# A change to a kernel

A Trainium2 kernel in raw Bass. Each change is traced through the code before it is run; then its result is given, and at the end why.

## The inputs

The reference program's inputs, by name, type and shape:

~~~text
x: float32 [3125, 48]
src: int32 [100000]
dst: int32 [100000]
edge_attr_40: float32 [100000, 40]
edge_type_8: int32 [100000]
edge_weight: float32 [100000]
edge_weight1: float32 [100000, 1]
node_type_119: int32 [3125]
node_vec: float32 [3125]
L0_gnn_Wq: float32 [4, 48, 48]
L0_gnn_gq: float32 [4, 48]
L0_gnn_bq: float32 [4, 48]
L0_gnn_Wk: float32 [4, 48, 48]
L0_gnn_gk: float32 [4, 48]
L0_gnn_bk: float32 [4, 48]
L0_gnn_Wm: float32 [4, 48, 48]
L0_gnn_Wu: float32 [4, 96, 48]
L0_gnn_go: float32 [4, 48]
L0_gnn_bo: float32 [4, 48]
L0_gnn_F1W: float32 [40, 48]
L0_gnn_F1b: float32 [48]
L0_gnn_F2W: float32 [48, 48]
L0_gnn_F2b: float32 [48]
L0_gnn_gn: float32 [48]
L0_gnn_bn: float32 [48]
L0_gnn_emb: float32 [119, 32]
L0_gnn_adapt: float32 [32, 32]
L3_gnn_weight1: float32 [8, 48, 48]
L3_gnn_weight2: float32 [8, 48, 48]
L3_gnn_bias1: float32 [48]
L3_gnn_bias2: float32 [48]
~~~

## The kernel

This version passes the check below. Parts that the changes do not touch are left out, as marked.

~~~python
import math
from contextlib import ExitStack
import numpy as np
import concourse.bass as bass
import concourse.mybir as mybir
F32 = mybir.dt.float32
BF16 = mybir.dt.bfloat16
F16 = mybir.dt.float16
I32 = mybir.dt.int32
ALU = mybir.AluOpType
ACT = mybir.ActivationFunctionType
X = mybir.AxisListType.X
P = 128
N = 3125
E = 100000
H = 48
# ... lines 17 to 19 left out
LAYERS = 4
NB = -(-N // P)
TAIL = N - (NB - 1) * P
EP = 125
ET = E // EP
PAIRS = NB * NB
G = 4
T = -(-(E // P + PAIRS + (G - 1) * NB) // (4 * G)) * (4 * G)
NG = T // G
# ... lines 29 to 34 left out
DW = 98
SW3 = 49
SPARE = 4 * G
T2 = -(-(E // P + NB) // (6 * G)) * (6 * G)
NG2 = T2 // G
WHERE = G
# ... lines 41 to 46 stand in the diff
    def __init__(self, engine, sem, base=0):
        self.engine, self.sem, self.base, self.n = engine, sem, base, 0
    def note(self, instruction):
        self.n += 1
        instruction.then_inc(self.sem, 1)
    def step(self, instruction):
        self.note(instruction)
        self.engine.wait_ge(self.sem, self.base + self.n)
def sort_edges(nc, mem, io):
    KT = 20
    RT = 8
# ... lines 58 to 60 left out
    RSLOTS = 4
    STEPS = 18
    READ = RT + 1
    FR = 12
    with ExitStack() as ctx:
        def sb(name, shape, dt):
            return ctx.enter_context(nc.sbuf_tensor(name, shape, dt))
        def ps(name, shape, dt=F32):
            return ctx.enter_context(nc.psum_tensor(name, shape, dt))
        def sem(name):
            return ctx.enter_context(nc.semaphore(name))
        sblk = sb("sblk", [EP, ET], F32)
# ... lines 73 to 80 left out
        def sb(name, shape, dt):
            return inner.enter_context(nc.sbuf_tensor(name, shape, dt))
# ... lines 83 to 97 left out
        tiles = sb("tiles", [NB, NB], F32)
        ends = sb("ends", [NB, NB], F32)
        rows = sb("rows", [NB, 1], F32)
        before = sb("before", [NB, 1], F32)
        base = sb("base", [NB, NB], F32)
        earlier = sb("earlier", [NB, NB], F32)
# ... lines 104 to 116 left out
        s_dve = sem("s_dve")
# ... lines 118 to 130 left out
        def inner_ps(name, shape, dt=F32):
            return inner.enter_context(nc.psum_tensor(name, shape, dt))
# ... lines 133 to 136 left out
        with nc.Block() as block:
            @block.sync
            def _(sp):
# ... lines 140 to 151 left out
                sp.wait_ge(s_filled, 16 * (T // FR) + 128)
# ... lines 153 to 218 left out
            def _(dve):
# ... lines 220 to 246 left out
                def one_hots(i, first=False):
                    for b in range(2):
                        if not first:
                            dve.wait_ge(s_cnt, 2 * i + b - 1)
                        cols = bass.ds(i * (2 * KT) + b * KT, KT)
                        iota = iota25[:].unsqueeze(1).to_broadcast([EP, KT, NB])
# ... lines 253 to 314 left out
                    ch.step(v.tensor_copy(mem["pair"][:, a:a + w], pair_ps[:, c, 0:w]))
                    ch.step(v.tensor_copy(mem["sblk_t"][:, a:a + w], sb_ps[:, c, 0:w]))
        inner.close()
        def sb(name, shape, dt):
            return ctx.enter_context(nc.sbuf_tensor(name, shape, dt))
# ... lines 320 to 324 left out
        same = sb("same", [EP, RT, EP], F32)
# ... lines 326 to 334 left out
        place = sb("place", [EP, RSLOTS, RT], I32)
# ... lines 336 to 365 left out
        with nc.Block() as block:
# ... lines 367 to 385 left out
            def _(pool):
                nc.gpsimd.memset(rec[:], 0.0).then_inc(s_zero, 1)
                nc.gpsimd.memset(hidden[:], 1.0).then_inc(s_zero, 1)
                with pool.Fori(0, RSTEPS // RSLOTS) as i:
                    for b in range(RSLOTS):
# ... lines 391 to 394 left out
                        pool.sem_inc(s_tick, 1)
# ... lines 396 to 402 left out
            def _(act):
                def evacuate(n, slot, first):
                    act.wait_ge(s_turned, n + 1)
                    nc.scalar.copy(ohbT[:, slot % 2, :, 0:EP], turned[slot % 2][:, :, 0:EP]).then_inc(s_evac, 1)
# ... lines 407 to 411 left out
                def silu(n, slot, first):
                    half = RT * EP // 2
# ... lines 414 to 421 left out
            def _(pe):
                def lists(n, slot, first):
# ... lines 424 to 427 left out
                    if past(n, 1):
                        pe.wait_ge(s_dve2, n * STEPS - (STEPS - READ))
# ... lines 430 to 434 left out
                def filters(n, slot, first):
                    pe.wait_ge(s_eat[slot], loaded(n, slot, 16, RSLOTS))
                    pe.sem_inc(s_tick, 1)
                    half = RT * EP // 2
# ... lines 439 to 441 left out
                def starts(n, slot, first):
                    pe.wait_ge(s_evac, n + 1)
                    pe.sem_inc(s_tick, 1)
# ... lines 445 to 461 left out
            def _(dve):
# ... lines 463 to 467 left out
                def hots(n, slot, first):
                    b = slot % 2
                    cols = bass.ds(n * RT, RT)
                    iota = iota25[:].unsqueeze(1).to_broadcast([EP, RT, NB])
                    v.tensor_tensor(ohc[:, b], dblk[:, cols].unsqueeze(2).to_broadcast([EP, RT, NB]), iota,
                                    ALU.is_equal)
                    v.tensor_copy(keyp[:, b], key[:, cols]).then_inc(s_hot, 1)
                    v.tensor_tensor(ohb[:, b], sblk[:, cols].unsqueeze(2).to_broadcast([EP, RT, NB]), iota,
                                    ALU.is_equal).then_inc(s_hot, 1)
                def ranks(n, slot, first):
                    b = slot % 2
                    ch = Chain(dve, s_dve2, n * STEPS)
                    cols = bass.ds(n * RT, RT)
                    if not first:
                        dve.wait_ge(s_scat[slot], loaded(n, slot, 16 * RT, RSLOTS) - 16 * RT)
                    v.tensor_copy(rec[:, slot, :, CW:GATES], meta[:, cols]).then_inc(s_meta, 1)
# ... lines 484 to 501 left out
                    dve.sem_inc(s_place, 1)
# ... lines 503 to 518 left out
def constants(nc, mem):
    with nc.sbuf_tensor("diff", [P, P], F32) as diff, nc.semaphore("s_diff") as s_diff, \
            nc.semaphore("s_made") as s_made, nc.Block() as block:
# ... lines 522 to 538 left out
def tile_tables(nc, mem):
    for name, shape, dt in (("where", [1, NG * WHERE], I32), ("spot", [1, T2], I32), ("goes_on", [P, NG], F32),
                            ("fresh", [P, NG], F32), ("last", [1, NB], I32)):
        mem[name] = nc.alloc_sbuf_tensor("m_" + name, shape, dt)
    with ExitStack() as ctx:
        def sb(name, shape, dt=F32):
            return ctx.enter_context(nc.sbuf_tensor(name, shape, dt))
        is_last = sb("is_last", [1, T])
        spare = sb("spare", [1, T])
        real = sb("real", [1, T])
        entry = sb("entry", [1, T])
        dblk = sb("dblk_t", [1, T])
        sblk = sb("sblk_c", [1, T])
        sums_at = sb("sums_at", [1, T2])
        bank = sb("bank", [1, T2])
        upto = sb("upto", [1, NB, NG])
        groups = sb("groups", [1, NB])
        s_iota = ctx.enter_context(nc.semaphore("s_iota"))
        s_tab = ctx.enter_context(nc.semaphore("s_tab"))
        pair = mem["pair"][0:1, :]
        where = mem["where"][:].rearrange("o (g k) -> o g k", k=WHERE)
        def by_group(row):
            return row[:].rearrange("o (g j) -> o g j", j=G)
# ... lines 562 to 568 stand in the diff
                v = nc.vector
                ch = Chain(dve, s_tab)
                ch.note(v.memset(mem["keep"][:, 0:1], 0.0))
                ch.note(v.tensor_tensor(mem["keep"][:, 1:T], mem["pair"][:, 1:T], mem["pair"][:, 0:T - 1],
                                        ALU.is_equal))
                ch.note(v.memset(is_last[:], 0.0))
                sblk_g = mem["sblk_t"][:].rearrange("p (g j) -> p g j", j=G)[:, :, 0]
                ch.note(v.memset(mem["goes_on"][:, 0:1], 0.0))
                ch.step(v.tensor_tensor(mem["goes_on"][:, 1:NG], sblk_g[:, 1:NG], sblk_g[:, 0:NG - 1], ALU.is_equal))
                ch.note(v.tensor_scalar(mem["fresh"][:], mem["goes_on"][:], 0.0, -2 * BIG, ALU.is_equal, ALU.mult))
                ch.step(v.tensor_tensor(upto[:], sblk_g[0:1].unsqueeze(1).to_broadcast([1, NB, NG]),
                                        mem["iota"][0:1, 0:NB].unsqueeze(2).to_broadcast([1, NB, NG]), ALU.is_le))
                ch.step(v.tensor_reduce(groups[:], upto[:], X, ALU.add))
                ch.step(v.tensor_scalar(mem["last"][:], groups[:], 1.0, None, ALU.subtract))
                ch.step(v.tensor_scalar(sblk[:], mem["sblk_t"][0:1, :], float(NB - 1), None, ALU.min))
# ... lines 584 to 590 stand in the diff
                ch.step(v.scalar_tensor_tensor(dblk[:], mem["sblk_t"][0:1, :], -float(NB), pair, ALU.mult, ALU.add))
                ch.step(v.tensor_scalar(where[:, :, 1:G], by_group(dblk)[:, :, 1:G], float(DW), None, ALU.mult))
                ch.step(v.tensor_scalar(sblk[:], sblk[:], float(SW3), None, ALU.mult))
                ch.step(v.scalar_tensor_tensor(where[:, :, 0], by_group(dblk)[:, :, 0], float(DW * FIRST),
                                               by_group(sblk)[:, :, 0], ALU.mult, ALU.add))
                blk2 = mem["blk2"][:]
                ch.step(v.tensor_scalar(blk2, blk2, float(NB - 1), None, ALU.min))
# ... lines 598 to 602 left out
def adjacency(nc, mem):
    SLOTS = 4
    with ExitStack() as ctx:
        room = Room(nc, ctx, "a_")
# ... lines 607 to 611 left out
        acc = room.sb("acc", [P, SLOTS * G, 2 * P])
        ptr = [room.ps(f"ptr{b}", [P, G, 2, P], BF16) for b in range(2)]
        sums = [room.ps(f"sums{b}", [P, G, 2 * P]) for b in range(2)]
        s_rec, s_oht, s_out = ([room.sem(f"{name}{b}") for b in range(SLOTS)] for name in ("s_rec", "s_oht", "s_out"))
        s_second = [room.sem(f"s_second{b}") for b in range(4)]
        s_hs, s_wide, s_hot, s_ptr, s_sums, s_turned, s_acc, s_init = (
            room.sem(n) for n in ("s_hs", "s_wide", "s_hot", "s_ptr", "s_sums", "s_turned", "s_acc", "s_init"))
        def store(engine, tiles):
# ... lines 620 to 631 stand in the diff
            def _(pool):
                for t in range(ET):
                    nc.gpsimd.indirect_dma_start(
                        out=mem["REC2"], out_offset=bass.IndirectOffsetOnAxis(ap=mem["place2"][:, t:t + 1], axis=0),
                        in_=mem["meta"][:, t, NORM - CW:META], in_offset=None).then_inc(s_second[t % 4], 16)
                for b in range(4):
                    pool.wait_ge(s_second[b], 16 * ET // 4)
            @block.sync
            def _(sp):
                in_turns(sp, [(store(sp, (0, 1, 2, 3)), 0)], SLOTS)
                for b in range(SLOTS):
                    sp.wait_ge(s_out[b], 16 * G * NG // SLOTS)
            @block.scalar
            def _(act):
# ... lines 646 to 649 left out
                def widen(n, b, first):
# ... lines 651 to 653 left out
                    nc.scalar.copy(hs_wide[:, b % 2], turned[:, b, :, 2]).then_inc(s_wide, 1)
                def store_turned(n, b, first):
# ... lines 656 to 658 left out
                    nc.scalar.copy(turned[:, b, :, 0:2], ptr[b % 2][:]).then_inc(s_turned, 1)
# ... lines 660 to 666 left out
            def _(pe):
# ... lines 668 to 675 left out
                def products(n, b, first):
                    pe.wait_ge(s_wide, n + 1)
                    if past(n, 2):
                        pe.wait_ge(s_acc, G * (n - 1))
                    for j in range(G):
                        nc.tensor.matmul(sums[b % 2][:, j, 0:P], turned[:, b, j, 2], hd[:, b, j], start=True, stop=True)
                        last = nc.tensor.matmul(sums[b % 2][:, j, P:2 * P], hs_wide[:, b % 2, j],
                                                hd_weighted[:, b % 2, j], start=True, stop=True)
                    last.then_inc(s_sums, 1)
                in_turns(pe, [(turn, 0), (products, 0)], SLOTS)
            @block.vector
            def _(dve):
# ... lines 688 to 706 left out
                        last = v.tensor_scalar(hd_weighted[:, b % 2, j], mem["iota"][:], column(b, j, DL),
                                               column(b, j, W), ALU.is_equal, ALU.mult)
                    last.then_inc(s_hot, 1)
                def add_up(j):
                    def stage(n, b, first):
                        if j == 0:
                            dve.wait_ge(s_sums, n + 1)
                            if not first:
                                dve.wait_ge(s_out[b], loaded(n, b, 16 * G, SLOTS) - 16 * G)
# ... lines 716 to 722 left out
                v.memset(acc[:, SLOTS * G - 1], 0.0).then_inc(s_init, 1)
# ... lines 724 to 726 left out
def scratch(nc):
    def dram(name, shape, dt=F32):
        return nc.dram_tensor(name, shape, dt, kind="Internal").ap()
    mem = {}
    mem["REC"] = dram("REC", [T * P, RW])
    mem["REC_G"] = mem["REC"].rearrange("(g p r) w -> g p (r w)", p=P, r=G)
    mem["REC2"] = dram("REC2", [T2 * P, META - 2])
# ... lines 734 to 740 stand in the diff
        mem[name] = nc.alloc_sbuf_tensor("m_" + name, shape, dt)
    return mem
def early(nc, ctx, mem, tiles):
    for name, shape, dt in tiles:
        mem[name] = ctx.enter_context(nc.sbuf_tensor("m_" + name, shape, dt, side="right"))
def numbers(mem, n, a, b):
    return mem["REC_G"][bass.ds(n, 1)].rearrange("g p (j w) -> p (g j) w", w=RW)[:, :, a:b]
class Room:
# ... lines 749 to 751 left out
    def sb(self, name, shape, dt=F32):
        return self.ctx.enter_context(self.nc.sbuf_tensor(self.prefix + name, shape, dt))
    def ps(self, name, shape, dt=F32):
        return self.ctx.enter_context(self.nc.psum_tensor(self.prefix + name, shape, dt))
    def sem(self, name):
        self.sems.append(self.nc.alloc_semaphore(self.prefix + name))
        return self.sems[-1]
# ... lines 759 to 761 left out
def in_turns(engine, stages, slots=2, count=NG):
# ... lines 763 to 778 left out
def laps(engine, stages, slots=12, count=NG):
# ... lines 780 to 806 left out
class NormScratch:
    def __init__(self, room):
# ... lines 809 to 811 left out
        self.root = room.sb("n_root", [P, NB])
        self.within = room.sb("n_within", [P, NB])
        self.s_var = room.sem("n_var_s")
        self.s_root = room.sem("n_root_s")
        self.count = 0
def norm(nc, dve, ch, sc, out, x, g=None, b=None):
# ... lines 818 to 832 left out
    dve.wait_ge(sc.s_root, sc.count)
# ... lines 834 to 840 left out
def norm_root(nc, act, sc, n):
    act.wait_ge(sc.s_var, n)
    nc.scalar.activation(sc.root[:], sc.var[:], ACT.Sqrt).then_inc(sc.s_root, 1)
# ... lines 844 to 850 left out
def turn_nodes(nc, pe, x, w, banks, s_turned, s_copied, ident):
    for q in range(-(-NB // 4)):
        if q >= 2:
            pe.wait_ge(s_copied, q - 1)
        for c in range(4 * q, min(4 * q + 4, NB)):
            last = nc.tensor.transpose(banks[q % 2][0:w, (c % 4) * P:(c % 4 + 1) * P], x[:, c], ident)
        last.then_inc(s_turned, 1)
def copy_turned(nc, act, xT, w, banks, s_turned, s_copied):
    for q in range(-(-NB // 4)):
        n = min(4, NB - 4 * q) * P
# ... lines 861 to 867 stand in the diff
                            ("nothing", [1, P], F32), ("zeros", [1, SPB * SW], F32)):
        mem[name] = nc.alloc_sbuf_tensor("m_" + name, shape, dt)
    for name, row in (("table_d", DW), ("table_s", SW3)):
# ... lines 871 to 877 stand in the diff
        ei = room.sb("ei", [P, NB, GD])
        eiT = room.sb("eiT", [GD, NB * P])
        gd = room.sb("gd", [P, NB, 81])
        rest = room.sb("rest", [P, NB, 81])
        adapt = room.sb("adapt", [GD, GD])
        clipped = room.sb("clipped", [P, NB])
        s_zero, s_z, s_x, s_w, s_ei = (room.sem(n) for n in ("s_zero", "s_z", "s_x", "s_w", "s_ei"))
        s_turned, s_copied, s_ej, s_dve, s_clip, s_log = (
            room.sem(n) for n in ("s_turned", "s_copied", "s_ej", "s_dve", "s_clip", "s_log"))
# ... lines 887 to 889 left out
        with nc.Block() as block:
            @block.sync
            def _(sp):
# ... lines 893 to 899 left out
                sp.dma_start(mem["x"][:, 0:NB - 1], io["x"][0:body].rearrange("(c p) f -> p c f", p=P)).then_inc(s_x, 16)
                sp.dma_start(mem["x"][0:TAIL, NB - 1], io["x"][body:N]).then_inc(s_x, 16)
                sp.dma_start(adapt[:], io["L0_gnn_adapt"]).then_inc(s_w, 16)
                k = 0
                for name in ("gn", "bn"):
                    sp.dma_start(mem["rows"][:, k], io["L0_gnn_" + name].partition_broadcast(P)).then_inc(s_w, 16)
# ... lines 906 to 911 left out
                sp.wait_ge(s_x, 32)
                sp.wait_ge(s_w, 16 * 11)
            @block.gpsimd
            def _(pool):
# ... lines 916 to 919 left out
                for c in range(NB):
                    nc.gpsimd.indirect_dma_start(
                        out=ei[:, c], out_offset=None, in_=io["L0_gnn_emb"],
                        in_offset=bass.IndirectOffsetOnAxis(ap=z[:, c:c + 1], axis=0)).then_inc(s_ei, 16)
# ... lines 924 to 930 left out
            def _(pe):
                pe.wait_ge(s_ei, 16 * NB)
                turn_nodes(nc, pe, ei, GD, banks, s_turned, s_copied, mem["ident"][:])
                pe.wait_ge(s_copied, QUADS)
# ... lines 935 to 940 left out
            def _(dve):
# ... lines 942 to 946 left out
                v.tensor_scalar(clipped[:], mem["mult"][:], 1.0, None, ALU.max).then_inc(s_clip, 1)
                dve.wait_ge(s_x, 32)
                ch.note(v.tensor_tensor(gd[:, :, 0:H], mem["x"][:], per_node(mem["mult"][:], H), ALU.mult))
                ch.note(v.tensor_copy(gd[:, :, 80], mem["mult"][:]))
# ... lines 951 to 958 left out
def load_places(nc, mem, n):
    _, values = nc.values_load_multi_w_load_instructions(
        mem["where"][0:1, bass.ds(n * WHERE, WHERE)], engines=[nc.tensor.engine], min_val=0,
        max_val=(NB - 1) * (DW * FIRST + SW3),
        skip_runtime_bounds_check_because="tile_tables works them out from blocks below NB")
    return values
def first_places(pe, mem, n, values):
    first = pe.snap(values[0] >> 11)
    at = [v.with_bounds(min_val=0, max_val=(NB - 1) * DW) for v in (first, *values[1:])]
# ... lines 968 to 978 left out
        for base in mem["table_s_at"]:
# ... lines 980 to 991 left out
        last = nc.tensor.matmul(out, hot, table[k][:, bass.ds(at, w)], start=(k == 0), stop=(k == 2))
    return last
def zero_sums(nc, mem, sums):
    for c in range(3):
        last = nc.tensor.matmul(sums[:, c, 0:SPB * SW], mem["nothing"][:], mem["zeros"][:], start=True, stop=False,
                                skip_group_check=True)
# ... lines 998 to 1004 left out
        ch.step(v.tensor_copy(mem["sums"][:, c * SPB:c * SPB + n], sums[:, c, 0:n * SW].rearrange(
            "p (c w) -> p c w", w=SW)))
def gate_pass(nc, mem):
    SLOTS = 12
    KEPT = 4
    with ExitStack() as ctx:
        room = Room(nc, ctx, "g_")
# ... lines 1012 to 1023 left out
        s_got, s_ej, s_cross, s_shift, s_scaled, s_gated, s_msg, s_rest, s_split, s_agg, s_part, s_dve = (
            room.sem(n) for n in ("s_got", "s_ej", "s_cross", "s_shift", "s_scaled", "s_gated", "s_msg", "s_rest",
                                  "s_split", "s_agg", "s_part", "s_dve"))
        got = [room.ps(f"got{b}", [P, G, 113]) for b in range(KEPT)]
        sums = [room.ps(f"sums{b}", [P, 512]) for b in range(2)]
        def upper(ap):
            return ap.bitcast(BF16).rearrange("p (w h) -> p w h", h=2)[:, :, 1]
        with nc.Block() as block:
            @block.sync
            def _(sp):
                def load(n, b, lap):
# ... lines 1035 to 1039 left out
                    sp.dma_start(hot[:, b].rearrange("p g k c -> p (g k c)"),
                                 mem["OHT"][bass.ds(n, 1)].rearrange("g p w -> p (g w)")).then_inc(s_in[b], 16)
                laps(sp, [(load, 0)], SLOTS)
            @block.scalar
            def _(act):
                def embeddings(n, b, lap):
# ... lines 1046 to 1050 left out
                    nc.scalar.copy(ejm[:, b % KEPT], got[b % KEPT][:, :, H:81]).then_inc(s_ej, 1)
# ... lines 1052 to 1057 left out
            def _(pe):
                at = {}
# ... lines 1060 to 1124 left out
def after_gate(nc, mem):
    with ExitStack() as ctx:
        room = Room(nc, ctx, "ag_")
        total = room.sb("total", [P, NB])
        s_dve = room.sem("s_dve")
        sc = NormScratch(room)
        with nc.Block() as block:
            @block.scalar
            def _(act):
                norm_root(nc, act, sc, 1)
            @block.vector
            def _(dve):
                v = nc.vector
                ch = Chain(dve, s_dve)
                ch.step(v.tensor_scalar(total[:], mem["sums"][:, :, H], 1e-8, None, ALU.max))
                ch.step(v.reciprocal(total[:], total[:]))
                ch.step(v.tensor_tensor(mem["h"][:], mem["sums"][:, :, 0:H], per_node(total[:], H), ALU.mult))
                ch.step(v.tensor_tensor(mem["h"][:], mem["h"][:], mem["x"][:], ALU.add))
                norm(nc, dve, ch, sc, mem["h"][:], mem["h"][:], mem["rows"][:, 0], mem["rows"][:, 1])
def attention_tables(nc, mem, io, layer):
    with ExitStack() as ctx:
        room = Room(nc, ctx, f"t{layer}_")
        hT = room.sb("hT", [H, NB * P])
        w = room.sb("w", [H, 2 * H])
        rows = room.sb("rows", [P, 4, H])
# ... lines 1150 to 1153 left out
        s_w, s_dve, s_turned, s_copied, s_qk = (room.sem(n) for n in ("s_w", "s_dve", "s_turned", "s_copied", "s_qk"))
# ... lines 1155 to 1197 left out
def attention_pass(nc, mem, layer):
    SLOTS = 12
    KEPT = 4
    with ExitStack() as ctx:
        room = Room(nc, ctx, f"s{layer}_")
# ... lines 1203 to 1219 left out
        s_rest, s_split, s_agg, s_part, s_dve, s_scale, s_exp = (
# ... lines 1221 to 1226 left out
        sums = room.ps("sums", [P, 512])
        def upper(ap):
            return ap.bitcast(BF16).rearrange("p (w h) -> p w h", h=2)[:, :, 1]
        with nc.Block() as block:
# ... lines 1231 to 1242 left out
            def _(pe):
                at = {}
# ... lines 1245 to 1325 left out
            def _(dve):
# ... lines 1327 to 1331 left out
                def products(n, b, lap):
                    dve.wait_ge(s_key, n + 1)
                    v.tensor_tensor(prod[:], key[:], gotq[b % 2], ALU.mult).then_inc(s_prod, 1)
# ... lines 1335 to 1375 left out
def add_groups(nc, dve, ch, mem, parts, carry):
# ... lines 1377 to 1379 left out
    dve.wait_ge(ch.sem, ch.base + ch.n)
    for c in range(NB):
        at = nc.vector.value_load(mem["last"][0:1, c:c + 1], min_val=0, max_val=NG - 1)
        ch.note(v.tensor_copy(mem["sums"][:, c], parts[:, :, bass.ds(at, 1)].rearrange("p w o -> p (w o)")))
    dve.wait_ge(ch.sem, ch.base + ch.n)
def update(nc, mem, io, layer):
    with ExitStack() as ctx:
        room = Room(nc, ctx, f"u{layer}_")
# ... lines 1388 to 1395 left out
        s_w, s_dve, s_turned, s_copied, s_turned2, s_copied2, s_mean, s_m, s_mc, s_z = (
            room.sem(n) for n in ("s_w", "s_dve", "s_turned", "s_copied", "s_turned2", "s_copied2", "s_mean", "s_m",
# ... lines 1398 to 1402 left out
        with nc.Block() as block:
            @block.sync
            def _(sp):
                sp.dma_start(wm[:], io["L0_gnn_Wm"][layer]).then_inc(s_w, 16)
                sp.dma_start(wu[:], io["L0_gnn_Wu"][layer].rearrange("(k p) n -> p k n", p=H)).then_inc(s_w, 16)
            @block.scalar
            def _(act):
                copy_turned(nc, act, hT, H, banks, s_turned, s_copied)
                copy_turned(nc, act, mT, H, banks, s_turned2, s_copied2)
                for q in range(QUADS):
                    n = min(4, NB - 4 * q) * P
                    act.wait_ge(s_m, q + 1)
                    nc.scalar.copy(aT[:, 4 * q * P:4 * q * P + n], mbank[q % 2][:, 0:n]).then_inc(s_mc, 1)
                norm_root(nc, act, sc, 1)
            @block.tensor
            def _(pe):
                turn_nodes(nc, pe, mem["h"], H, banks, s_turned, s_copied, mem["ident"][:])
                pe.wait_ge(s_copied, QUADS)
# ... lines 1421 to 1440 left out
                ch.step(v.tensor_scalar(den[:], mem["sums"][:, :, H], 1e-10, None, ALU.add))
                ch.step(v.reciprocal(den[:], den[:]))
                v.tensor_tensor(mean[:], mem["sums"][:, :, 0:H], per_node(den[:], H), ALU.mult).then_inc(s_mean, 1)
# ... lines 1444 to 1452 left out
def residual_norm(nc, mem, out, add, k):
    with ExitStack() as ctx:
        room = Room(nc, ctx, f"r{k}_")
        s_dve = room.sem("s_dve")
        sc = NormScratch(room)
        with nc.Block() as block:
            @block.scalar
            def _(act):
                norm_root(nc, act, sc, 1)
            @block.vector
            def _(dve):
                ch = Chain(dve, s_dve)
# ... lines 1465 to 1603 stand in the diff
def relation_nodes(nc, mem, io):
    with ExitStack() as ctx:
        room = Room(nc, ctx, "q_")
        xT = room.sb("xT", [H, NB * P])
        h1T = room.sb("h1T", [H, 2, NB * P])
# ... lines 1609 to 1612 left out
        s_w, s_turned, s_copied, s_h1, s_h1c, s_h2, s_h2c, s_out = (
            room.sem(n) for n in ("s_w", "s_turned", "s_copied", "s_h1", "s_h1c", "s_h2", "s_h2c", "s_out"))
        banks = [room.ps(f"bank{b}", [P, 512]) for b in range(2)]
        h2p = [room.ps(f"h2p{b}", [P, 3, 512]) for b in range(2)]
        with nc.Block() as block:
            @block.sync
            def _(sp):
# ... lines 1620 to 1623 left out
                sp.dma_start(mem["H2"].rearrange("(c p) w -> p c w", p=P), h2[:]).then_inc(s_out, 16)
                sp.wait_ge(s_out, 16)
# ... lines 1626 to 1639 left out
            def _(pe):
                turn_nodes(nc, pe, mem["x"], H, banks, s_turned, s_copied, mem["ident"][:])
                pe.wait_ge(s_copied, QUADS)
# ... lines 1643 to 1652 left out
                for r in range(RELS):
                    if r + 1 < RELS:
                        hidden(r + 1)
                    pe.wait_ge(s_h1c, (r + 1) * QUADS)
# ... lines 1657 to 1671 left out
def relation_pass(nc, mem):
    SLOTS = 6
    with ExitStack() as ctx:
        room = Room(nc, ctx, "l_")
        rec = room.sb("rec", [P, SLOTS, G, GATES - NORM])
        row = room.sb("row", [P, SLOTS, G, H])
# ... lines 1678 to 1681 left out
        s_msg, s_agg, s_dve, s_zero, s_tick = (room.sem(n) for n in ("s_msg", "s_agg", "s_dve", "s_zero", "s_tick"))
        sums = room.ps("sums", [P, 3, 512])
        table = mem["H2"].rearrange("n (r w) -> (n r) w", w=H)
        with nc.Block() as block:
            @block.sync
            def _(sp):
                def load(n, b, lap):
                    if past(n, SLOTS):
                        sp.wait_ge(s_msg, n - (SLOTS - 1))
                    sp.dma_start(rec[:, b], mem["REC2_G"][bass.ds(n, 1)].rearrange("g p (j w) -> p (g j) w", w=META - 2)).then_inc(s_in[b], 16)
                laps(sp, [(load, 0)], SLOTS, NG2)
            @block.gpsimd
            def _(pool):
                def rows(n, b, lap):
# ... lines 1696 to 1698 left out
                    pool.sem_inc(s_tick, 1)
# ... lines 1700 to 1707 left out
            def _(pe):
                def add(n, b, lap):
                    pe.wait_ge(s_msg, n + 1)
                    at = spots(nc, mem, n)
# ... lines 1712 to 1717 left out
            def _(dve):
# ... lines 1719 to 1721 left out
                def messages(n, b, lap):
# ... lines 1723 to 1726 left out
                    ch.note(v.tensor_tensor(oh[:, b], mem["iota"][:].unsqueeze(1).to_broadcast([P, G, P]),
                                            rec[:, b, :, DL - NORM:DL - NORM + 1].to_broadcast([P, G, P]), ALU.is_equal))
# ... lines 1729 to 1731 left out
                    dve.sem_inc(s_msg, 1)
# ... lines 1733 to 1736 left out
def finish(nc, mem, io, out):
    with ExitStack() as ctx:
        room = Room(nc, ctx, "f_")
        b2 = room.sb("b2", [P, H])
        result = room.sb("result", [P, NB, H])
        s_w, s_dve, s_done, s_out = (room.sem(n) for n in ("s_w", "s_dve", "s_done", "s_out"))
        sc = NormScratch(room)
        body = (NB - 1) * P
        with nc.Block() as block:
            @block.sync
            def _(sp):
                sp.dma_start(b2[:], io["L3_gnn_bias2"].partition_broadcast(P)).then_inc(s_w, 16)
                sp.wait_ge(s_done, 1)
                sp.dma_start(out[0:body].rearrange("(c p) f -> p c f", p=P), result[:, 0:NB - 1]).then_inc(s_out, 16)
                sp.dma_start(out[body:N], result[0:TAIL, NB - 1]).then_inc(s_out, 16)
                sp.wait_ge(s_out, 32)
# ... lines 1753 to 1756 left out
            def _(dve):
# ... lines 1758 to 1763 left out
                dve.sem_inc(s_done, 1)
def gnn_stack(nc, io, out):
    mem = scratch(nc)
    constants(nc, mem)
    with ExitStack() as ctx:
        early(nc, ctx, mem, (("pair", [P, T], F32), ("sblk_t", [P, T], F32), ("meta", [EP, ET, META], F32),
                             ("place2", [EP, ET], I32), ("blk2", [1, T2], F32)))
        sort_edges(nc, mem, io)
# ... lines 1772 to 1784 stand in the diff
    propagate(nc, mem, 1, 10, 0)
    residual_norm(nc, mem, mem["x"][:], mem["h"][:], 2)
    relation_nodes(nc, mem, io)
    relation_pass(nc, mem)
    finish(nc, mem, io, out)
INS = ("x", "src", "dst", "edge_attr_40", "edge_type_8", "edge_weight", "edge_weight1", "node_type_119", "node_vec",
# ... lines 1791 to 1793 left out
def kernel(**inputs):
# ... lines 1795 to 1797 left out
    arrays, io = {}, {}
    for name in INS:
        a = np.ascontiguousarray(inputs[name])
        arrays["in_" + name] = a
        io[name] = nc.dram_tensor("in_" + name, a.shape, mybir.dt.from_np(a.dtype), kind="ExternalInput").ap()
    turned = np.ascontiguousarray(arrays["in_edge_attr_40"].reshape(EP, ET, RBF).transpose(2, 1, 0))
    arrays["in_edge_attr_T"] = turned
    io["edge_attr_T"] = nc.dram_tensor("in_edge_attr_T", turned.shape, F32, kind="ExternalInput").ap()
# ... lines 1806 to 1809 left out
~~~

## The check

Each version is built for the chip and then run in the instruction-level simulator with its race detector on. The run must end, and the outputs must be finite and agree with the reference within bounds. A version can fail by a data race, a semaphore race, a deadlock, NaN or inf, wrong values, a read of memory that it has not written, or a refusal by the build. The simulator fills memory that was never written with NaN and refuses most reads of bytes that still belong to an earlier tile.

## Change 1, to the kernel above

~~~diff
--- before.py
+++ after.py
@@ -41,6 +41,7 @@
 FIRST = 2048
 SW = H + 1
 SPB = 10
+ROW = 2 * P * NB
 HOT = 3
 CAP = 60.0
 class Chain:
@@ -562,7 +563,7 @@
         with nc.Block() as block:
             @block.gpsimd
             def _(pool):
-                nc.gpsimd.iota(spare[:], [[0, T // SPARE], [1, SPARE]], base=PAIRS, channel_multiplier=0,
+                nc.gpsimd.iota(spare[:], [[0, T // SPARE], [1, SPARE]], base=NB * ROW, channel_multiplier=0,
                                allow_small_or_imprecise_dtypes=True).then_inc(s_iota, 1)
             @block.vector
             def _(dve):
@@ -584,7 +585,8 @@
                 ch.step(v.tensor_tensor(is_last[:, 0:T - 1], pair[:, 1:T], pair[:, 0:T - 1], ALU.not_equal))
                 ch.step(v.scalar_tensor_tensor(real[:], pair, float(PAIRS), is_last[:], ALU.is_lt, ALU.mult))
                 dve.wait_ge(s_iota, 1)
-                ch.step(v.tensor_tensor(entry[:], pair, spare[:], ALU.subtract))
+                ch.step(v.scalar_tensor_tensor(entry[:], sblk[:], float(ROW - NB), pair, ALU.mult, ALU.add))
+                ch.step(v.tensor_tensor(entry[:], entry[:], spare[:], ALU.subtract))
                 ch.step(v.tensor_tensor(entry[:], entry[:], real[:], ALU.mult))
                 ch.step(v.tensor_tensor(entry[:], entry[:], spare[:], ALU.add))
                 ch.step(v.tensor_copy(mem["entry"][:], entry[:]))
@@ -620,12 +622,13 @@
             def stage(n, b, first):
                 _, at = nc.values_load_multi_w_load_instructions(
                     mem["entry"][0:1, bass.ds(n * G + tiles[0], len(tiles))], engines=[engine.engine], min_val=0,
-                    max_val=PAIRS + SPARE - 1,
+                    max_val=NB * ROW + SPARE - 1,
                     skip_runtime_bounds_check_because="tile_tables takes them from pairs and spare places")
                 for k, j in enumerate(tiles):
                     engine.wait_ge(s_acc, n * G + (j + 1))
-                    engine.dma_start(mem["ADJ"][bass.ds(at[k], 1)].rearrange("a p c -> p (a c)"),
-                                     acc[:, b * G + j]).then_inc(s_out[b], 16)
+                    place = mem["ADJ"][bass.ds(at[k], ROW)].rearrange("(p h d) c -> p h d c", p=P, h=2)
+                    engine.dma_start(place[:, :, 0], acc[:, b * G + j].rearrange("p (h c) -> p h c", h=2)
+                                     ).then_inc(s_out[b], 16)
             return stage
         with nc.Block() as block:
             @block.gpsimd
@@ -734,7 +737,7 @@
     mem["REC2_G"] = mem["REC2"].rearrange("(g p r) w -> g p (r w)", p=P, r=G)
     mem["OHT"] = dram("OHT", [NG, P, G * HOT * P], BF16)
     mem["H2"] = dram("H2", [NB * P, RELS * H])
-    mem["ADJ"] = dram("ADJ", [PAIRS + SPARE, P, 2 * P])
+    mem["ADJ"] = dram("ADJ", [(NB + 2) * ROW, P])
     for name, shape, dt in (("ident_bf", [P, P], BF16), ("ident_hf", [P, P], F16), ("ident", [P, P], F32),
                             ("apart", [P, P], BF16), ("upper", [P, P], F32), ("lower", [P, P], F32),
                             ("iota", [P, P], F32), ("iota_bf", [P, P], BF16), ("cap", [P, G], F32)):
@@ -861,7 +864,7 @@
         act.wait_ge(s_turned, q + 1)
         nc.scalar.copy(xT[0:w, 4 * q * P:4 * q * P + n], banks[q % 2][0:w, 0:n]).then_inc(s_copied, 1)
 QUADS = -(-NB // 4)
-def start_nodes(nc, mem, io):
+def start_nodes(nc, mem, io, tables):
     for name, shape, dt in (("h", [P, NB, H], F32), ("x", [P, NB, H], F32), ("mult", [P, NB], F32),
                             ("logm", [P, NB], F32), ("sums", [P, NB, SW], F32),
                             ("rows", [P, 2 + 2 * LAYERS, H], F32),
@@ -871,7 +874,7 @@
         mem[name], mem[name + "_at"] = [], []
         for k in range(3):
             mem[name + "_at"].append(-(-nc.sbuf_base // 32) * 32)
-            mem[name].append(nc.alloc_sbuf_tensor(f"m_{name}{k}", [P, NB * row], BF16))
+            mem[name].append(tables.enter_context(nc.sbuf_tensor(f"m_{name}{k}", [P, NB * row], BF16)))
     with ExitStack() as ctx:
         room = Room(nc, ctx, "i_")
         z = room.sb("z", [P, NB], I32)
@@ -1465,139 +1468,177 @@
                 ch.step(nc.vector.tensor_tensor(mem["x"][:], mem["x"][:], add, ALU.add))
                 norm(nc, dve, ch, sc, out, mem["x"][:])
 def propagate(nc, mem, half, steps, degrees):
-    SLOTS = 5
-    TURNS = NB // SLOTS
+    SLOTS = 3
+    HELD = (3, 7, 11, 15, 19, 23, 24)
+    PASSING = [s for s in range(NB) if s not in HELD]
+    LAPS = len(PASSING) // SLOTS
+    SIDE = P // 2
+    EVEN, ODD = (NB + 1) // 2, NB // 2
+    FOURS = -(-EVEN // 4)
+    BACKS = -(-NB // SPB)
     rounds = steps + degrees
     with ExitStack() as ctx:
         room = Room(nc, ctx, f"p{half}_")
-        block_row = room.sb("row", [P, SLOTS, NB * P])
-        f = mem["h"]
-        feats = room.sb("feats", [P, SLOTS, H])
-        fT = room.sb("fT", [H, NB * P])
-        add = room.sb("add", [H, NB * P])
+        row = room.sb("row", [P, SLOTS, NB * P])
+        held = room.sb("held", [P, len(HELD), NB * P])
+        feats = room.sb("feats", [P, NB, SIDE])
+        fT = room.sb("fT", [P, EVEN * P])
+        add = room.sb("add", [P, EVEN * P])
         if degrees:
-            root = room.sb("root", [H, NB * P])
-            factor = room.sb("factor", [H, NB * P])
+            root = room.sb("root", [P, EVEN * P])
+            factor = room.sb("factor", [P, EVEN * P])
         s_row = [room.sem(f"s_row{u}") for u in range(SLOTS)]
-        s_used, s_f, s_feats, s_dve, s_deg, s_root, s_x, s_up, s_back = (
-            room.sem(n) for n in ("s_used", "s_f", "s_feats", "s_dve", "s_deg", "s_root", "s_x", "s_up", "s_back"))
+        s_held = [room.sem(f"s_held{r}") for r in range(len(HELD))]
+        s_used, s_f, s_dve, s_deg, s_root, s_x, s_up, s_back, s_sum = (
+            room.sem(n) for n in ("s_used", "s_f", "s_dve", "s_deg", "s_root", "s_x", "s_up", "s_back", "s_sum"))
         s_tick = room.sem("s_tick")
-        acc = room.ps("acc", [P, QUADS, 512])
-        rows = mem["ADJ"][0:PAIRS].rearrange("(s d) p c -> s p d c", d=NB)
-        def quad(q):
-            n = min(4, NB - 4 * q)
-            return 4 * q, n, slice(4 * q * P, (4 * q + n) * P)
+        acc = room.ps("acc", [P, FOURS, 512])
+        back = room.ps("back", [P, BACKS, 512])
+        rows = mem["ADJ"][0:NB * ROW].rearrange("(s p h d) c -> s p h (d c)", s=NB, p=P, h=2)
+        def blocks(q, odd):
+            return range(4 * q, min(4 * q + 4, ODD if odd else EVEN))
+        def four(q):
+            n = len(blocks(q, 0)) * P
+            return slice(0, P if len(blocks(q, 1)) else SIDE), slice(q * 512, q * 512 + n), n
         with nc.Block() as block:
             @block.sync
             def _(sp):
                 with sp.Fori(0, rounds) as k:
-                    with sp.Fori(0, TURNS) as i:
-                        for u in range(SLOTS):
-                            sp.wait_ge(s_used, k * NB + i * SLOTS + u + 1)
-                            sp.dma_start(block_row[:, u].rearrange("p (d c) -> p d c", c=P),
-                                         rows[bass.ds(i * SLOTS + u, 1), :, :, half * P:(half + 1) * P].rearrange(
-                                             "s p d c -> p (s d) c")).then_inc(s_row[u], 16)
+                    for m, s in enumerate(PASSING):
+                        sp.wait_ge(s_used, k * len(PASSING) + m + 1)
+                        sp.dma_start(row[:, m % SLOTS], rows[s, :, half]).then_inc(s_row[m % SLOTS], 16)
             @block.tensor
             def _(pe):
-                for q in range(QUADS):
-                    at, n, _cols = quad(q)
-                    for c in range(n):
-                        last = nc.tensor.transpose(acc[0:H, q, c * P:(c + 1) * P], mem["x"][:, at + c],
-                                                   mem["ident"][:])
-                    last.then_inc(s_x, 1)
+                for odd in range(2):
+                    for q in range(FOURS):
+                        for c in blocks(q, odd):
+                            last = nc.tensor.matmul(acc[odd * SIDE:odd * SIDE + H, q, (c % 4) * P:(c % 4 + 1) * P],
+                                                    mem["x"][:, 2 * c + odd], mem["ident"][:], start=True, stop=True)
+                        if blocks(q, odd):
+                            last.then_inc(s_x, 1)
                 pe.sem_inc(s_used, SLOTS)
-                def products(k, i, first):
-                    for u in range(SLOTS):
-                        pe.wait_ge(s_row[u], k * (16 * TURNS) + i * 16 + 16)
-                        pe.wait_ge(s_feats, k * NB + i * SLOTS + u + 1)
-                        for q in range(QUADS):
-                            _at, n, cols = quad(q)
-                            last = nc.tensor.matmul(acc[0:H, q, 0:n * P], feats[:, u], block_row[:, u, cols],
-                                                    start=first and u == 0, stop=False, skip_group_check=True)
+                def products(k, s):
+                    if s in HELD:
+                        source = held[:, HELD.index(s)]
+                        pe.wait_ge(s_held[HELD.index(s)], 16)
+                    else:
+                        m = PASSING.index(s)
+                        source = row[:, m % SLOTS]
+                        pe.wait_ge(s_row[m % SLOTS], k * (16 * LAPS) + 16 * (m // SLOTS) + 16)
+                    if s % SPB == 0:
+                        pe.wait_ge(s_f, k * BACKS + s // SPB + 1)
+                    for q in range(FOURS):
+                        for odd in range(2):
+                            n = len(blocks(q, odd))
+                            if n:
+                                at = (8 * q + odd) * P
+                                last = nc.tensor.matmul(
+                                    acc[odd * SIDE:(odd + 1) * SIDE, q, 0:n * P].rearrange("w (c e) -> w c e", e=P),
+                                    feats[:, s],
+                                    source.rearrange("p (c e) -> p c e", e=P)[:, 8 * q + odd:8 * q + odd + 2 * n - 1:2],
+                                    start=s == 0, stop=False, skip_group_check=True)
+                    if s not in HELD:
                         last.then_inc(s_used, 1)
+                    elif s == NB - 1:
+                        last.then_inc(s_sum, 1)
                 with pe.Fori(0, rounds) as k:
-                    pe.wait_ge(s_f, k * QUADS + QUADS)
-                    products(k, 0, True)
-                    with pe.Fori(1, TURNS) as i:
-                        products(k, i, False)
-                    for q in range(QUADS):
-                        pe.wait_ge(s_up, k * QUADS + q + 1)
+                    for s in range(NB):
+                        products(k, s)
+                    for g in range(BACKS):
+                        own = range(g * SPB, min((g + 1) * SPB, NB))
+                        pe.wait_ge(s_up, k * FOURS + own[-1] // 8 + 1)
                         pe.sem_inc(s_tick, 1)
-                        at, n, _cols = quad(q)
-                        for c in range(n):
-                            last = nc.tensor.transpose(acc[:, q, c * H:(c + 1) * H],
-                                                       fT[:, (at + c) * P:(at + c + 1) * P], mem["ident"][0:H, 0:H])
+                        for c in own:
+                            at = (c % 2) * SIDE
+                            last = nc.tensor.transpose(back[:, g, (c % SPB) * H:(c % SPB + 1) * H],
+                                                       fT[at:at + H, (c // 2) * P:(c // 2 + 1) * P],
+                                                       mem["ident"][at:at + H, at:at + H])
                         last.then_inc(s_back, 1)
             @block.scalar
             def _(act):
-                def hand_over(k):
-                    act.wait_ge(s_f, k * QUADS + QUADS)
-                    with act.Fori(0, TURNS) as i:
-                        for u in range(SLOTS):
-                            act.wait_ge(s_used, k * NB + i * SLOTS + u + 1)
-                            nc.scalar.copy(feats[:, u], f[:, bass.ds(i * SLOTS + u, 1)].rearrange("p s w -> p (s w)")
-                                           ).then_inc(s_feats, 1)
+                for r, s in enumerate(HELD):
+                    act.dma_start(held[:, r], rows[s, :, half]).then_inc(s_held[r], 16)
                 def take_back(k):
-                    for q in range(QUADS):
-                        act.wait_ge(s_back, k * QUADS + q + 1)
-                        at, n, _cols = quad(q)
-                        nc.scalar.copy(f[:, at:at + n], acc[:, q, 0:n * H].rearrange("p (c w) -> p c w", w=H)
-                                       ).then_inc(s_f, 1)
+                    for g in range(BACKS):
+                        n = min(SPB, NB - g * SPB)
+                        act.wait_ge(s_back, k * BACKS + g + 1)
+                        nc.scalar.copy(feats[:, g * SPB:g * SPB + n, 0:H],
+                                       back[:, g, 0:n * H].rearrange("p (c w) -> p c w", w=H)).then_inc(s_f, 1)
                 if degrees:
-                    hand_over(0)
                     act.wait_ge(s_deg, 1)
                     nc.scalar.activation(root[:], factor[:], ACT.Sqrt).then_inc(s_root, 1)
                     take_back(0)
                 with act.Fori(degrees, rounds) as k:
-                    hand_over(k)
                     take_back(k)
+                act.wait_ge(s_f, (rounds + 1) * BACKS)
+                nc.scalar.copy(mem["h"][:], feats[:, :, 0:H])
             @block.vector
             def _(dve):
                 v = nc.vector
                 ch = Chain(dve, s_dve)
-                for q in range(QUADS):
-                    _at, n, cols = quad(q)
-                    dve.wait_ge(s_x, q + 1)
-                    if degrees:
-                        ch.note(v.tensor_copy(add[:, cols], acc[0:H, q, 0:n * P]))
-                    else:
-                        ch.note(v.tensor_scalar(add[:, cols], acc[0:H, q, 0:n * P], 0.1, None, ALU.mult))
+                ch.note(v.memset(feats[:], 0.0))
+                ch.note(v.memset(add[:], 0.0))
+                ch.step(v.memset(fT[:], 0.0))
                 if degrees:
-                    ch.step(v.memset(f[:], 1.0))
+                    ch.note(v.memset(factor[:], 1.0))
+                    ch.step(v.memset(feats[:, :, 0:H], 1.0))
                 else:
-                    ch.step(v.tensor_copy(f[:], mem["x"][:]))
-                dve.sem_inc(s_f, QUADS)
+                    ch.step(v.tensor_copy(feats[:, :, 0:H], mem["x"][:]))
+                for odd in range(2):
+                    for q in range(FOURS):
+                        n = len(blocks(q, odd)) * P
+                        if n:
+                            dve.wait_ge(s_x, odd * FOURS + q + 1)
+                            out = add[odd * SIDE:odd * SIDE + H, q * 512:q * 512 + n]
+                            got = acc[odd * SIDE:odd * SIDE + H, q, 0:n]
+                            if degrees:
+                                ch.note(v.tensor_copy(out, got))
+                            else:
+                                ch.note(v.tensor_scalar(out, got, 0.1, None, ALU.mult))
+                dve.wait_ge(s_dve, ch.n)
+                dve.sem_inc(s_f, BACKS)
                 if degrees:
-                    dve.wait_ge(s_used, SLOTS + NB)
-                    for q in range(QUADS):
-                        _at, n, cols = quad(q)
-                        ch.step(v.tensor_scalar(factor[:, cols], acc[0:H, q, 0:n * P], 1.0, None, ALU.add))
+                    dve.wait_ge(s_sum, 1)
+                    for q in range(FOURS):
+                        own, cols, n = four(q)
+                        ch.note(v.tensor_scalar(factor[own, cols], acc[own, q, 0:n], 1.0, None, ALU.add))
+                    dve.wait_ge(s_dve, ch.n)
                     dve.sem_inc(s_deg, 1)
                     dve.wait_ge(s_root, 1)
                     ch.step(v.reciprocal(factor[:], root[:]))
                     ch.step(v.tensor_tensor(fT[:], add[:], factor[:], ALU.mult))
-                    dve.sem_inc(s_up, QUADS)
+                    dve.sem_inc(s_up, FOURS)
                     ch.note(v.tensor_scalar(add[:], fT[:], 0.8, None, ALU.mult))
                     ch.step(v.scalar_tensor_tensor(factor[:], factor[:], 0.2, factor[:], ALU.mult, ALU.mult))
                 fixed = ch.n
                 def step(k, last=False):
-                    STEPS = QUADS + 2 if degrees else 0
-                    ch = Chain(dve, s_dve, k * STEPS + fixed)
-                    dve.wait_ge(s_used, k * NB + SLOTS + (degrees + 1) * NB)
-                    for q in range(QUADS):
-                        _at, n, cols = quad(q)
-                        if degrees:
-                            ch.note(v.tensor_tensor(fT[:, cols], acc[0:H, q, 0:n * P], fT[:, cols], ALU.add))
-                        else:
-                            v.scalar_tensor_tensor(fT[:, cols], acc[0:H, q, 0:n * P], 0.9, add[:, cols],
+                    dve.wait_ge(s_sum, k + degrees + 1)
+                    if not degrees:
+                        for q in range(FOURS):
+                            own, cols, n = four(q)
+                            v.scalar_tensor_tensor(fT[own, cols], acc[own, q, 0:n], 0.9, add[own, cols],
                                                    ALU.mult, ALU.add).then_inc(s_up, 1)
-                    if degrees:
-                        dve.wait_ge(s_dve, k * STEPS + fixed + QUADS)
-                        ch.step(v.tensor_tensor(fT[:], fT[:], factor[:], ALU.mult))
-                        ch.step(v.tensor_tensor(fT[:], fT[:], add[:], ALU.add))
-                        if last:
-                            ch.step(v.tensor_tensor(fT[:], fT[:], root[:], ALU.mult))
-                        dve.sem_inc(s_up, QUADS)
+                        return
+                    ch = Chain(dve, s_dve, k * (2 * FOURS) + fixed)
+                    for pair in ((0, 1), (2, 3)):
+                        done = ch.n
+                        for q in pair:
+                            own, cols, n = four(q)
+                            ch.note(v.tensor_tensor(fT[own, cols], acc[own, q, 0:n], fT[own, cols], ALU.add))
+                        for q in pair:
+                            own, cols, n = four(q)
+                            dve.wait_ge(s_dve, ch.base + (done + q % 2 + 1))
+                            ch.note(v.tensor_tensor(fT[own, cols], fT[own, cols], factor[own, cols], ALU.mult))
+                        for q in pair:
+                            own, cols, n = four(q)
+                            dve.wait_ge(s_dve, ch.base + (done + q % 2 + 3))
+                            if last:
+                                ch.step(v.tensor_tensor(fT[own, cols], fT[own, cols], add[own, cols], ALU.add))
+                                v.tensor_tensor(fT[own, cols], fT[own, cols], root[own, cols], ALU.mult
+                                                ).then_inc(s_up, 1)
+                            else:
+                                v.tensor_tensor(fT[own, cols], fT[own, cols], add[own, cols], ALU.add
+                                                ).then_inc(s_up, 1)
                 with dve.Fori(0, steps - 1) as k:
                     step(k)
                 step(steps - 1, last=True)
@@ -1772,13 +1813,14 @@
         early(nc, ctx, mem, (("keep", [P, T], F32), ("entry", [1, T], I32)))
         tile_tables(nc, mem)
         adjacency(nc, mem)
-    start_nodes(nc, mem, io)
-    gate_pass(nc, mem)
-    after_gate(nc, mem)
-    for layer in range(LAYERS):
-        attention_tables(nc, mem, io, layer)
-        attention_pass(nc, mem, layer)
-        update(nc, mem, io, layer)
+    with ExitStack() as tables:
+        start_nodes(nc, mem, io, tables)
+        gate_pass(nc, mem)
+        after_gate(nc, mem)
+        for layer in range(LAYERS):
+            attention_tables(nc, mem, io, layer)
+            attention_pass(nc, mem, layer)
+            update(nc, mem, io, layer)
     residual_norm(nc, mem, mem["x"][:], mem["h"][:], 0)
     propagate(nc, mem, 0, 5, 1)
     residual_norm(nc, mem, mem["x"][:], mem["h"][:], 1)
~~~

### Trace

1. Hunks in order.
- Constant `ROW = 2*P*NB` = 6400.
- `tile_tables`: the iota base moves to 160000, and `entry` is built from `sblk` and `pair`.
- `adjacency.store`: new bound, a ROW-long window into ADJ, and a `[P, 2, P]` store.
- `scratch`: ADJ becomes `[27*6400, 128]`.
- `start_nodes`: the `table_*` tensors move onto an ExitStack.
- `propagate` is rewritten: 3 streaming slots, 7 held rows, `feats`, `fT`/`add` folded over two partition halves, PSUM `acc` and `back`, new `s_held` and `s_sum`.
- `gnn_stack`: wraps the layers in `tables`.

2. Sizes. NB=25, EVEN=13, ODD=12, FOURS=4, BACKS=3, PASSING=18, LAPS=6. T: 781+625+75=1481, rounded up to 1488; NG=372.

3. `entry`. Is `sblk` still the unscaled block? `sblk` comes from the `float(NB - 1)` min, stepped earlier; the `float(SW3)` multiply stands later. Real entries are s*6375 + s*25 + d = 6400s+d, at most 153624, exact in fp32. The subtract, multiply and add of `spare` are each stepped, so non-real tiles give 160000..160015.

4. The store. `(p h d) c` over 6400 rows gives d=25, and `place[:, :, 0]` is row at+50p+25h. Source and target are both `[128, 2, 128]`. For a real pair the row is 6400s+50p+25h+d, which is exactly what `"(s p h d) c -> s p h (d c)"` reads. The last window ends at 160015+6400=166415, below 172800. Spare offsets up to 15 are below 25, so distinct spares never share a row. The same spare recurs after 16 tiles, in the same acc slot, whose refill waits on `s_out[b]`. Row order across DMAs does not matter, and SP's closing `s_out` waits cover all of them.

5. Are all 25 d of a row written? Coverage of the 625 pairs is decided by the sort, which is not printed in full; the set of real pairs stored is unchanged by the diff.

6. `tables`. Nothing is allocated permanently after it inside `start_nodes`, and the stack closes before the propagations, which name no table. The first read by the passes is inside the `with`.

7. Space in propagate, half 0: row 38400, held 89600, feats 6400, fT, add, root and factor 4*6656=26624; together 161024. Lasting tensors printed: about 19.1 KB (`h`, `x`, `sums`, `rows` and so on), 3.1 KB of constants, 12.3 KB of tables. The total is about 195.5 KB against about 208 KiB. PSUM: 4+3=7 banks of 8.

8. Row streaming. `s_used` starts at 3. Load L waits for L+1, so L-2 rows are consumed, including row L-3 of the same slot (18 is a multiple of 3). L=0,1,2 pass at once; L=3 needs one product; round 1, m=0 needs 19, so 16 consumed, including L=15. PE waits `k*96 + 16*(m//3) + 16`: m=17 in round 0 gives 96, round 1 m=0 gives 112. One DMA per semaphore is in flight. Held rows have one semaphore each, with 16 reached once.

9. Product shapes. For q=0 even the source slice is 0:7:2, four blocks; odd is 1:8:2. For q=2 odd it is 17:24:2. For q=3 even it is 24:25:2, one block, and odd is empty. `feats[:, s]` is 64 wide, so outputs fill partitions 0-63 and 64-127.

10. Do two `start` matmuls in one bank clear each other? The Trainium skill's PSUM page makes the cleared region bank × 32-partition quadrants written. The even tile owns quadrants 0-1 and the odd one 2-3, so both groups accumulate. These are column tiles, which that page allows in one bank at the same time.

11. Unwritten bytes. `feats` is memset whole, then columns 0:48 filled, so columns 48-63 stay zero and acc rows 48-63 and 112-127 become zero. `factor` is memset to 1.0, `add` and `fT` to 0. For q=3 `four` gives only partitions 0:64; `root` and `reciprocal` then see 1.0 elsewhere. No NaN source appears.

12. Start-up. `s_x` gets 4 increments for even, 3 for odd; DVE waits 1..4 then 5..7. PE may write `acc[64:112, q]` while DVE reads `acc[0:48, q]`. Is that a bank conflict? Quadrants 2-3 against 0-1 run clean by the same PSUM page, and no byte overlaps. The first product waits `s_f`, raised after `dve.wait_ge(s_dve, ch.n)`, so it cannot overwrite the copies.

13. Round handshakes. `s_sum` rises on s=24, q=3, which is in HELD, so the `elif` is reached. Step k waits k+degrees+1: 1 for half 1, 2 for half 0. PE matmuls complete in order, so the earlier transposes have read `fT` before DVE rewrites it. `s_up` waits: g=0 ends at block 9, needing 2; g=1 at 19, needing 3; g=2 at 24, needing 4. With degrees, the first round gets 4 by `sem_inc`, and steps add 4 each in q order.

14. `s_f`: round 0 needs 1,2,3 from DVE; round 1 needs 4,5,6 from ACT. ACT overwrites `feats` only after `s_back`, behind all products of that round. PE rewrites `back[g]` only after the waits at s=0,10,20 saw all three copies. The closing wait is 3*(rounds+1): 18 and 33, both reached; then ACT fills `mem["h"]`.

15. DVE chain in `step`, base `k*8 + fixed`: adds 1,2, multiplies waiting 1 and 2, counting 3,4, last adds waiting 3,4; the second pair 5..8. Eight counts match `2*FOURS`. In the last step the two `ch.step`s shift `done` to 6, and the waits 7..10 follow it. The arithmetic (acc+fT)*factor+add, then root, matches the removed code.

16. Transposes back. Odd blocks read `fT[64:112]` with `ident[64:112, 64:112]`, both starting at 64, legal and a true identity. Columns reach 480 of 512. But c even and c odd use row groups 0 and 64, and write one bank `back[:, g]` with no wait between. Is it a conflict? The Trainium skill's PSUM page says different row tiles may not access one bank at once, and that the chip raises a collision. The outputs are disjoint columns, issued in order by one engine; whether the simulator models two PE tiles overlapping is not stated. This remains open.

17. Removed waits: `s_feats` and `hand_over` guarded a feats ring that no longer exists; `s_f` now guards the full copy.

18. Forecast: counts, layouts and space close, so a pass is likelier. The riskiest new access is the alternating row-tile transposes into `back`; only PE's program order and disjoint columns cover them, so a bank conflict is the leading way to fail, ahead of a bank-level complaint in step 12.

Verdict before the run: it passes the check (chance of passing: 68 in 100).

### Result

The version failed with a data race.

~~~text
PsumBankConflict: PSUM bank conflict (core 0): PE WRITE(p0_back) and the earlier PE WRITE(p0_back) both use PSUM bank 4, partitions 0-31, and nothing orders them: the earlier instruction is PE instruction #95931 and engine PE is only synchronized with PE instructions through #95930. PSUM collision: two Tensor Engine matmuls from different row tiles (stationary operands at SBUF partitions 0 and 64, tiling mode 64x128) write the same PSUM bank quadrant (partitions 0-127 and 0-127) without ordering. The PE array runs different row tiles of one tiling mode concurrently; on trn2 this is NRT error 1004 (PSUM_COLLISION) at 4 or more fp32 columns per matmul and silently wrong sums at 1-2 columns.
Prior Instruction I-37904 :  PE Matmult out=[dt.float32@p0_back_set:[[1536, 128], [1, 48]]] in=[dt.float32@m_ident_set:[[128, 48], [1, 48]], dt.float32@p0_fT_set:[[1664, 48], [1, 128]]] start_tensor_calc=True stop_tensor_calc=True is_transpose=True tile_size=(64, 128) tile_position=(0, 0) 
Current Instruction I-37905 :  PE Matmult out=[dt.float32@p0_back_set+48:[[1536, 128], [1, 48]]] in=[dt.float32@m_ident_set+8256:[[128, 48], [1, 48]], dt.float32@p0_fT_set+106496:[[1664, 48], [1, 128]]] start_tensor_calc=True stop_tensor_calc=True is_transpose=True tile_size=(64, 128) tile_position=(64, 0) 
~~~

## Trying a fix

Step 16 of the trace found this fault. In `p0_back`, bank 4, I-37904 takes `fT` from partition 0 and I-37905 from 64, both 64x128 row tiles, unordered. A repair can supply a wait, or one row tile; full-height operands give the latter without new counts.

~~~diff
--- before.py
+++ after.py
@@ -1551,7 +1551,7 @@
                         for c in own:
                             at = (c % 2) * SIDE
-                            last = nc.tensor.transpose(back[:, g, (c % SPB) * H:(c % SPB + 1) * H],
-                                                       fT[at:at + H, (c // 2) * P:(c // 2 + 1) * P],
-                                                       mem["ident"][at:at + H, at:at + H])
+                            last = nc.tensor.matmul(back[:, g, (c % SPB) * H:(c % SPB + 1) * H],
+                                                    fT[:, (c // 2) * P:(c // 2 + 1) * P],
+                                                    mem["ident"][:, at:at + H], start=True, stop=True)
                         last.then_inc(s_back, 1)
             @block.scalar
~~~

Every operand now starts at partition 0 and spans 128 rows, so one row tile writes `back`. Columns 0:48 or 64:112 of `ident` select the wanted half; every other row of `fT` is finite, and block 24's missing partner stays zero. The existing `s_up` counts cover both halves, since each column quad is written together. Space and counts stay. The remaining risk is a later fault that the first stop hid, or a rounding difference from a plain matmul. Chance of passing: 86 in 100.

The patched version passed the check.

The run confirms that reading both halves of `fT` at full height removes the unordered row tiles, and that the zero and finite rows beside the selected ones do no harm in the simulator; the patched version was not run on a chip. This cures the fault without an added wait. The folded layout and every count stay; given up are the transpose form and the separate half-height row tiles.

## Why change 1 failed

The Trainium skill's PSUM page decides the case: different row tiles may not access one PSUM bank at the same time, and software must order them. Disjoint columns do not help. Before the change, `fT` had only the `H` partitions from 0 up, so all back-transposes shared one row tile.

A chip would be harmed (not run here): the page measured error 1004 at four or more fp32 columns, and these matmuls write 48.

The trace in hindsight. Step 16 reached the exact lines and quoted the right rule, then left the matter open because "whether the simulator models two PE tiles overlapping is not stated". It noted disjoint columns and in-order issue, which step 18 took as cover. Neither closes it: the PSUM page's row-tile case concerns two writes of the one TensorE, and the Trainium skill's TensorE page has matmuls of different row groups run concurrently. The printed slices `fT[at:at + H, ...]` with `at` 0 or 64, and the shared `back[:, g, ...]`, settled it before the run, yet step 18 still forecast a pass.

Step 14 also miscounts: half 0 has `rounds` = 5+1 = 6, so the closing wait is 7*3 = 21, not 18; it is reached by 3 from the vector engine plus 6*3 from ACT. Step 12's acceptance of different quadrants stands, and the patched version keeps that overlap.

To carry over. When a change folds a TensorE operand over two partition halves, list each matmul's row tile from the operands' start partition, and check that unordered matmuls of different row tiles of one tiling mode never write the same 32-partition quadrant of one PSUM bank; giving each row tile its own bank is the simple form. Disjoint columns or program order do not clear them.
